# A change to a kernel

A Trainium2 kernel in raw Bass. Each change is traced through the code before it is run; then its result is given, and at the end why.

## The inputs

From the reference program:

~~~python
kernel_name = 'mk_xattn_ffn_d1_seqx_r4_9e4585'
~~~

The reference program's inputs, by name, type and shape:

~~~text
x: float32 [4, 512, 512]
ctx_1024: float32 [4, 512, 256]
L0_xattn_Wq: float32 [128, 256]
L0_xattn_bq: float32 [128]
L0_xattn_Wk: float32 [128, 256]
L0_xattn_bk: float32 [128]
L0_ffn_gate: float32 [8, 512]
L0_ffn_expert_bias: float32 [8]
L0_ffn_w1: float32 [8, 256, 512]
L0_ffn_w2: float32 [8, 512, 256]
L0_ffn_w3: float32 [8, 256, 512]
L0_ffn_shared_w1: float32 [256, 512]
L0_ffn_shared_w2: float32 [512, 256]
L0_ffn_shared_w3: float32 [256, 512]
~~~

## The kernel

This version passes the check below. Parts that the changes do not touch are left out, as marked.

~~~python
from contextlib import ExitStack
import concourse.bass as bass
from concourse import mybir
F32 = mybir.dt.float32
F32R = mybir.dt.float32r
BF16 = mybir.dt.bfloat16
I32 = mybir.dt.int32
U32 = mybir.dt.uint32
ALU = mybir.AluOpType
ACT = mybir.ActivationFunctionType
AX_X = mybir.AxisListType.X
P = 128
def build(nc, x, x_t, ctx_t, wq_t, wk_t, bq, bk, gate_t, bias, w13_t, w2_t, sw13_t, sw2_t, out):
    B, L, N = x.shape
    C = ctx_t.shape[1]
    D = wq_t.shape[1]
    E = w13_t.shape[0]
    HID = w2_t.shape[1]
    T = L // P
    G = B * T
    NC = N // P
    CC = C // P
    HC = HID // P
    TOPK = 2
    TILES = G * TOPK + E - 1
    EPS = 1e-5
    assert N == 512 and L == 512 and D == P and 2 * HID == 512
    x_rows = x.rearrange("b (t p) n -> b p t n", p=P)
    out_rows = out.rearrange("b (t p) n -> p (b t) n", p=P)
    xt_rows = x_t.rearrange("b (c p) l -> b p c l", p=P)
    ctx_rows = ctx_t.rearrange("b (c p) l -> b p c l", p=P)
    rows_x = nc.dram_tensor("rows_x", (TOPK * G * P, N), BF16, kind="Internal").ap()
    rows_x_out = rows_x.rearrange("(k g p) n -> p k g n", k=TOPK, p=P)
    slots_y = nc.dram_tensor("slots_y", (TILES * P, N), BF16, kind="Internal").ap()
    with ExitStack() as ctx:
        def sb(name, shape, dt=F32):
            return ctx.enter_context(nc.sbuf_tensor(name, shape, dt))
        def sem(name):
            return ctx.enter_context(nc.semaphore(name))
# ... lines 40 to 50 left out
        w2_sb = sb("w2_sb", [P, E, HC, N], BF16)
        wqk_sb = sb("wqk_sb", [P, 2, CC, D])
        bqk_sb = sb("bqk_sb", [P, 2])
        gate_sb = sb("gate_sb", [P, NC, E])
# ... lines 55 to 99 left out
        with ExitStack() as stage_a:
            xth_sb, xtl_sb, pth_sb, ptl_sb = (
                stage_a.enter_context(nc.sbuf_tensor(n, [P, NC, L], F32R)) for n in ("xth_sb", "xtl_sb", "pth_sb", "ptl_sb"))
            p_sb = stage_a.enter_context(nc.sbuf_tensor("p_sb", [P, T, L], F32))
# ... lines 104 to 110 left out
        SH_FIRST = HC * B - 1
        RING = 4
# ... lines 113 to 127 left out
        bank = [ctx.enter_context(nc.psum_tensor(f"bank{i}", [P, 512], F32)) for i in range(8)]
        S = bank[0:3]
        TR = bank[3:5]
        O = bank[5:7]
        GB = bank[7]
        SU = [[bank[0:2], bank[3:5]][n % 2] for n in range(SH_FIRST - 1)] + [bank[5:7], bank[0:2]]
        XE = bank[0:2]
        HE = bank[2:4]
        HT = [bank[4], bank[7]]
        YE = bank[5:7]
        SY = [bank[4], bank[7], bank[2], bank[3], bank[5], bank[6]]
        AHEAD = 4
        bqk_in, small_in, sw_in = (sem(n) for n in ("bqk_in", "small_in", "sw_in"))
        wqk_in = [sem(f"wqk_in{i}") for i in range(2)]
        xs_out = sem("xs_out")
        ctx_in = sem("ctx_in")
        xt_in = sem("xt_in")
        x_in = [sem(f"x_in{i}") for i in range(B)]
        w_in = sem("w_in")
        const_made, ident_made = sem("const_made"), sem("ident_made")
        proj_done, qk_ready, e_done = sem("proj_done"), sem("qk_ready"), sem("e_done")
        max_ready, exp_done, rinv_ready, pn_ready = (sem(n) for n in ("max_ready", "exp_done", "rinv_ready", "pn_ready"))
        tr_done = [sem(f"tr_done{i}") for i in range(2)]
        tr_out = [sem(f"tr_out{i}") for i in range(2)]
        plo_ready = [sem(f"plo_ready{i}") for i in range(2)]
        xhi_ready, xlo_ready = sem("xhi_ready"), sem("xlo_ready")
        pv_done, ln1_ready, xshift_ready, x1_ready, ln2_ready, xn_ready = (
            sem(n) for n in ("pv_done", "ln1_ready", "xshift_ready", "x1_ready", "ln2_ready", "xn_ready"))
        gate_done, zt_done, expz_ready, top_ready = (sem(n) for n in ("gate_done", "zt_done", "expz_ready", "top_ready"))
        xs_ready = [sem(f"xs_ready{k}") for k in range(TOPK)]
        dve_step = sem("dve_step")
        var1_ready, ln1_step, var2_ready, ln2_step = (
            sem(n) for n in ("var1_ready", "ln1_step", "var2_ready", "ln2_step"))
        zt_ready = sem("zt_ready")
        rank_done, table_ready, hi_ready, number_ready, lo_ready, turn_done, rows_ready = (
            sem(n) for n in ("rank_done", "table_ready", "hi_ready", "number_ready", "lo_ready", "turn_done", "rows_ready"))
        su_done, sg_ready, sh_ready, sd_done = (
            sem(n) for n in ("su_done", "sg_ready", "sh_ready", "sd_done"))
        swhi_ready, swlo_ready, xnhi_ready, xnlo_ready = (
            sem(n) for n in ("swhi_ready", "swlo_ready", "xnhi_ready", "xnlo_ready"))
        xe_in = [sem(f"xe_in{i}") for i in range(RING)]
        ye_out = [sem(f"ye_out{i}") for i in range(RING)]
        xtr_done, xet_ready, up_done, ge_ready, he_ready, htr_done, het_ready, down_done, ye_ready = (
            sem(n) for n in ("xtr_done", "xet_ready", "up_done", "ge_ready", "he_ready", "htr_done",
                             "het_ready", "down_done", "ye_ready"))
        gathered = [sem(f"gathered{g}") for g in range(G)]
        final_ready, stored = sem("final_ready"), sem("stored")
        def group_p(b):
            return 0 if b == 0 else 2 * b - 1
        def group_x(b):
            return min(2 * b + 2, 2 * B - 1)
        def used(group, t):
            return group * (T // 2) + t // 2 + 1
        def tr_bank(group, t):
            return S[t - 2] if group == group_p(B - 1) and t >= 2 else TR[t % 2]
        def split_before(group, t):
            groups_p = [group_p(b) for b in range(B)]
            return (T // 2) * sum(p < group for p in groups_p) + (t // 2 if group in groups_p else 0)
        block = ctx.enter_context(nc.Block())
        @block.sync
        def _(sp):
            def load_rows(b):
                if b >= 1:
                    sp.wait_ge(proj_done, 2 * b)
                sp.dma_start(ctx_sb[:, :, :], ctx_rows[b]).then_inc(ctx_in, 16)
                sp.dma_start(x_sb[:, b * T:(b + 1) * T, :], x_rows[b]).then_inc(x_in[b], 16)
            def load_xt(b):
                if b >= 1:
                    sp.wait_ge(xlo_ready, T * b)
                sp.dma_start(xt_sb[:, :, :], xt_rows[b]).then_inc(xt_in, 16)
            def store_rows(b):
                for k in range(TOPK):
                    sp.wait_ge(xs_ready[k], T * (b + 1))
                    sp.dma_start(rows_x_out[:, k, b * T:(b + 1) * T, :], xs_sb[:, k, :, :]).then_inc(xs_out, 16)
            sp.dma_start(wqk_sb[:, 0, :, :], wq_t.rearrange("(c p) d -> p c d", p=P)).then_inc(wqk_in[0], 16)
            load_rows(0)
            load_xt(0)
            sp.dma_start(gate_sb[:, :, :], gate_t.rearrange("(c p) e -> p c e", p=P)).then_inc(small_in, 16)
            sp.dma_start(bias_sb[:, :], bias).then_inc(small_in, 16)
            for b in range(1, B):
                load_rows(b)
                if b == B - 1:
                    store_rows(0)
                load_xt(b)
            sp.wait_ge(proj_done, 2 * B)
            sp.dma_start(sw2_sb, sw2_t.rearrange("(c p) n -> p c n", p=P)).then_inc(sw_in, 16)
            store_rows(1)
            sp.wait_ge(xlo_ready, T * B)
            sp.dma_start(sw13_sb, sw13_t.rearrange("(c p) n -> p c n", p=P)).then_inc(sw_in, 16)
            for b in range(2, B):
                store_rows(b)
            def store_tile(i, r):
                sp.wait_ge(ye_ready, i + 1)
                sp.dma_start(slots_y[bass.ds(i * P, P), :], ye_sb[:, r, :]).then_inc(ye_out[r], 16)
            with sp.Fori(0, TILES - 1, 2) as i:
                for r in range(2):
                    store_tile(i + r, r)
            store_tile(TILES - 1, 0)
            for g in range(G):
                sp.wait_ge(final_ready, g + 1)
                sp.dma_start(out_rows[:, g, :], x_sb[:, g, :]).then_inc(stored, 16)
            sp.wait_ge(stored, 16 * G)
        @block.gpsimd
        def _(pool):
            nc.gpsimd.memset(ident_f[:, :], 0.0).then_inc(const_made, 1)
            nc.gpsimd.memset(ident_b[:, :], 0.0).then_inc(const_made, 1)
            nc.gpsimd.memset(ones_b[:, :], 1.0).then_inc(const_made, 1)
            nc.gpsimd.memset(ones8[:, :], 1.0).then_inc(const_made, 1)
            nc.gpsimd.memset(mhalf[:, :], -0.5).then_inc(const_made, 1)
            nc.gpsimd.memset(chosen[:, :, :], 0.0).then_inc(const_made, 1)
            nc.gpsimd.iota(iota_e[:, :], [[1, E]], base=0, channel_multiplier=0,
                           allow_small_or_imprecise_dtypes=True).then_inc(const_made, 1)
            nc.gpsimd.iota(iota_t[:, :], [[1, TILES]], base=0, channel_multiplier=0,
                           allow_small_or_imprecise_dtypes=True).then_inc(const_made, 1)
            nc.gpsimd.iota(iota_lo[:, :], [[1, P]], base=0, channel_multiplier=0,
                           allow_small_or_imprecise_dtypes=True).then_inc(const_made, 1)
            nc.gpsimd.iota(iota_p[:, :], [[1, 1]], base=0, channel_multiplier=1,
                           allow_small_or_imprecise_dtypes=True).then_inc(const_made, 1)
            nc.gpsimd.iota(choice_no[:, :], [[1, TOPK * G]], base=0, channel_multiplier=0,
                           allow_small_or_imprecise_dtypes=True).then_inc(const_made, 1)
            pool.wait_ge(const_made, 11)
            nc.gpsimd.affine_select(out=ident_f[:, :], in_=ident_f[:, :], compare_op=ALU.not_equal, fill=1.0,
                                    base=0, pattern=[[-1, P]], channel_multiplier=1).then_inc(ident_made, 1)
            nc.gpsimd.affine_select(out=ident_b[:, :], in_=ident_b[:, :], compare_op=ALU.not_equal, fill=1.0,
                                    base=0, pattern=[[-1, P]], channel_multiplier=1).then_inc(ident_made, 1)
            nc.gpsimd.affine_select(out=before_b[:, :], in_=ones_b[:, :], compare_op=ALU.is_gt, fill=0.0,
                                    base=0, pattern=[[1, P]], channel_multiplier=-1).then_inc(ident_made, 1)
            def load_experts(lo, hi):
                for e in range(lo, hi):
                    pool.dma_start(w13_sb[:, e, :, :], w13_t[e].rearrange("(c p) n -> p c n", p=P)).then_inc(w_in, 16)
                    pool.dma_start(w2_sb[:, e, :, :], w2_t[e].rearrange("(c p) n -> p c n", p=P)).then_inc(w_in, 16)
            def layernorm_terms(b, stat, var, var_ready, rstd, shift, step, ready):
                g = slice(b * T, (b + 1) * T)
                pool.wait_ge(var_ready, b + 1)
                nc.gpsimd.tensor_tensor(rstd[:, g], var[:, g], mhalf[:, :], ALU.pow).then_inc(step, 1)
                pool.wait_ge(step, 2 * b + 1)
                nc.gpsimd.tensor_tensor(shift[:, g], stat[:, g, 0], rstd[:, g], ALU.mult).then_inc(step, 1)
                pool.wait_ge(step, 2 * b + 2)
                nc.gpsimd.tensor_scalar(shift[:, g], shift[:, g], -1.0, 1.0, ALU.mult, ALU.mult).then_inc(ready, 1)
            def shift_x(b):
                pool.wait_ge(ln1_ready, b + 1)
                for t in range(T):
                    g = b * T + t
                    nc.gpsimd.tensor_scalar(x_sb[:, g, :], x_sb[:, g, :], shift1[:, g:g + 1], 1.0,
                                            ALU.add, ALU.mult).then_inc(xshift_ready, 1)
            def normalise(b):
                pool.wait_ge(rinv_ready, b + 1)
                for t in range(T):
                    g = b * T + t
                    nc.gpsimd.tensor_scalar(p_sb[:, t, :], p_sb[:, t, :], rinv[:, g:g + 1], 1.0,
                                            ALU.mult, ALU.mult).then_inc(pn_ready, 1)
            def scale_rows(b):
                pool.wait_ge(top_ready, b + 1)
                if b >= 1:
                    pool.wait_ge(xs_out, 16 * TOPK * b)
                for t in range(T):
                    g = b * T + t
                    nc.gpsimd.tensor_scalar(xs_sb[:, 0, t, :], xn_sb[:, t, :], topscore[:, 0, g:g + 1], 1.0,
                                            ALU.mult, ALU.mult).then_inc(xs_ready[0], 1)
            def x_lo(b, lo, hi):
                for t in range(lo, hi):
                    cols = slice(t * P, (t + 1) * P)
                    pool.wait_ge(xhi_ready, b * T + t + 1)
                    nc.gpsimd.tensor_tensor(xtl_sb[:, :, cols], xt_sb[:, :, cols], xth_sb[:, :, cols].bitcast(F32),
                                            ALU.subtract).then_inc(xlo_ready, 1)
            def w_lo():
                for c in range(NC):
                    pool.wait_ge(swhi_ready, c + 1)
                    nc.gpsimd.tensor_tensor(swl_sb[:, c, :], sw13_sb[:, c, :], swh_sb[:, c, :].bitcast(F32),
                                            ALU.subtract).then_inc(swlo_ready, 1)
            def xn_lo(b):
                if b < 2:
                    pool.wait_ge(pv_done, G)
                else:
                    pool.wait_ge(su_done, HC * (b - 1))
                for c in range(NC):
                    pool.wait_ge(xnhi_ready, NC * b + c + 1)
                    nc.gpsimd.tensor_tensor(xnl_sb[:, b % 2, c, :], xnt_sb[:, c, b * L:(b + 1) * L],
                                            xnh_sb[:, b % 2, c, :].bitcast(F32), ALU.subtract).then_inc(xnlo_ready, 1)
# ... lines 307 to 311 left out
            for j in range(B):
                if j + 1 < B:
# ... lines 314 to 316 left out
                    x_lo(j + 1, 0, T - 1)
                else:
                    w_lo()
                if j >= 1:
# ... lines 321 to 341 left out
                pool.indirect_dma_start(
                    out=xe_sb[:, i % RING, :], out_offset=None,
                    in_=rows_x, in_offset=bass.IndirectOffsetOnAxis(ap=row_i[:, i:i + 1], axis=0),
                ).then_inc(xe_in[i % RING], 16)
            pool.wait_ge(down_done, TILES)
            pool.wait_ge(ye_out[0], 16 * ((TILES + 1) // 2))
            pool.wait_ge(ye_out[1], 16 * (TILES // 2))
            for g in range(G):
                for k in range(TOPK):
                    pool.indirect_dma_start(
                        out=yg_sb[:, k, g, :], out_offset=None,
                        in_=slots_y, in_offset=bass.IndirectOffsetOnAxis(ap=slot_i[:, k * G + g:k * G + g + 1], axis=0),
                    ).then_inc(gathered[g], 16)
        @block.scalar
        def _(act):
            def project_out(b, lo, hi):
                for i in range(lo, hi):
                    act.wait_ge(proj_done, 2 * b + i + 1)
                    if b >= 1:
                        act.wait_ge(e_done, T * b)
                    nc.scalar.activation(qk_sb[:, i, :], S[i][:, :], ACT.Identity,
                                         bias=bqk_sb[:, i:i + 1]).then_inc(qk_ready, 1)
            def exps(b):
                for t in range(T):
                    g = b * T + t
                    act.wait_ge(max_ready, g + 1)
                    if b >= 1:
                        act.wait_ge(tr_done[t % 2], used(group_p(b - 1), t))
                    nc.scalar.activation(p_sb[:, t, :], S[(2 + t) % 3][:, :], ACT.Exp,
                                         bias=negmax[:, g:g + 1],
                                         accum_out=rowsum[:, g:g + 1]).then_inc(exp_done, 1)
            def p_out(b, lo, hi):
                if b >= 1:
                    act.wait_ge(pv_done, T * b)
                for t in range(lo, hi):
                    act.wait_ge(tr_done[t % 2], used(group_p(b), t))
                    nc.scalar.activation(pth_sb[:, :, t * P:(t + 1) * P], tr_bank(group_p(b), t)[:, :].rearrange("p (c m) -> p c m", c=NC),
                                         ACT.Copy).then_inc(tr_out[t % 2], 1)
            def x_out(b):
                for t in range(0, T, 2):
                    g = b * T + t
                    act.wait_ge(tr_done[0], used(group_x(b), t))
                    nc.scalar.activation(xnt_sb[:, :, g * P:(g + 1) * P],
                                         TR[0][:, :].rearrange("p (c m) -> p c m", c=NC), ACT.Copy).then_inc(tr_out[0], 1)
            def gate_exp(b):
                act.wait_ge(gate_done, b + 1)
                if b >= 1:
                    act.wait_ge(zt_done, b)
                nc.scalar.activation(expzt[:, :], GB[0:E, :], ACT.Exp, scale=-1.0).then_inc(zt_ready, 1)
            def scale_rows(b, lo, hi):
                act.wait_ge(top_ready, b + 1)
                if b >= 1:
                    act.wait_ge(xs_out, 16 * TOPK * b)
                for t in range(lo, hi):
                    g = b * T + t
                    nc.scalar.activation(xs_sb[:, 1, t, :], xn_sb[:, t, :], ACT.Copy,
                                         scale=topscore[:, 1, g:g + 1]).then_inc(xs_ready[1], 1)
            act.dma_start(wqk_sb[:, 1, :, :], wk_t.rearrange("(c p) d -> p c d", p=P)).then_inc(wqk_in[1], 16)
            act.dma_start(bqk_sb[:, 0:1], bq).then_inc(bqk_in, 16)
            act.dma_start(bqk_sb[:, 1:2], bk).then_inc(bqk_in, 16)
            act.wait_ge(bqk_in, 32)
            def x_hi(b, lo, hi):
                for t in range(lo, hi):
                    cols = slice(t * P, (t + 1) * P)
                    if t == 0:
                        act.wait_ge(xt_in, 16 * (b + 1))
                    if b >= 1:
                        act.wait_ge(pv_done, (b - 1) * T + t + 1)
                    nc.scalar.activation(xth_sb[:, :, cols], xt_sb[:, :, cols], ACT.Copy).then_inc(xhi_ready, 1)
            def w_hi():
                act.wait_ge(sw_in, 32)
                for c in range(NC):
                    nc.scalar.activation(swh_sb[:, c, :], sw13_sb[:, c, :], ACT.Copy).then_inc(swhi_ready, 1)
            def xn_hi(b):
                if b < 2:
                    act.wait_ge(pv_done, G)
                else:
                    act.wait_ge(su_done, HC * (b - 1))
                if b == B - 1:
                    act.wait_ge(tr_out[1], used(group_x(b), T - 1))
                for c in range(NC):
                    nc.scalar.activation(xnh_sb[:, b % 2, c, :], xnt_sb[:, c, b * L:(b + 1) * L],
                                         ACT.Copy).then_inc(xnhi_ready, 1)
            project_out(0, 0, 2)
            exps(0)
            x_hi(0, 0, T)
            project_out(1, 0, 1)
            for j in range(B):
                p_out(j, 0, 2)
                if j >= 2 and j + 1 < B:
                    scale_rows(j - 2, 0, 2)
                if j == 0:
                    project_out(1, 1, 2)
                elif j + 1 < B:
                    project_out(j + 1, 0, 1)
                p_out(j, 2, T)
                if j >= 2:
                    scale_rows(j - 2, 2 if j + 1 < B else 0, T)
                if 1 <= j and j + 1 < B:
                    project_out(j + 1, 1, 2)
                if j >= 1:
                    x_hi(j, T - 1, T)
                if j + 1 < B:
                    exps(j + 1)
                if j >= 1:
                    x_out(j - 1)
                if j + 1 < B:
                    x_hi(j + 1, 0, 1)
                if j >= 1:
                    gate_exp(j - 1)
                if j + 1 < B:
                    x_hi(j + 1, 1, T - 1)
            w_hi()
            scale_rows(B - 2, 0, T)
            def shared_silu(lo, hi):
                for n in range(lo, hi):
                    act.wait_ge(su_done, n + 1)
                    if n >= 2:
                        act.wait_ge(sh_ready, n - 1)
                    nc.scalar.activation(sg_sb[n % 2], SU[n][0][:, :], ACT.Silu).then_inc(sg_ready, 1)
            xn_hi(0)
            shared_silu(0, 1)
            x_out(B - 1)
            xn_hi(1)
            shared_silu(1, 2)
            gate_exp(B - 1)
            xn_hi(2)
            shared_silu(2, 3)
            scale_rows(B - 1, 0, T)
            shared_silu(3, 4)
            xn_hi(3)
            shared_silu(4, SH_FIRST)
            def silu(i, r):
                act.wait_ge(up_done, i + 1)
                nc.scalar.activation(ge_sb[:, r, :], HE[r][:, 0:HID], ACT.Silu).then_inc(ge_ready, 1)
            def het_out(i, r):
                act.wait_ge(htr_done, i + 1)
                nc.scalar.activation(het_sb[:, r, :], HT[r][:, 0:HID // 2].bitcast(BF16), ACT.Copy).then_inc(het_ready, 1)
            def ye_copy(i, r, stores):
                act.wait_ge(down_done, i + 1)
                if stores is not None:
                    act.wait_ge(ye_out[r], stores)
                nc.scalar.activation(ye_sb[:, r, :], YE[r][:, :], ACT.Copy).then_inc(ye_ready, 1)
            silu(0, 0)
            for i in range(3):
                silu(i + 1, (i + 1) % 2)
                het_out(i, i % 2)
                if i >= 1:
                    ye_copy(i - 1, (i + 1) % 2, None)
            with act.Fori(3, TILES - 4, 8) as i:
                for u in range(8):
                    n, r = i + u, (3 + u) % 2
                    silu(n + 1, 1 - r)
                    het_out(n, r)
                    ye_copy(n - 1, 1 - r, 8 * i - 8 + 16 * (u // 2))
            for i in range(TILES - 4, TILES + 1):
                if i + 1 < TILES:
                    silu(i + 1, (i + 1) % 2)
                if i < TILES:
                    het_out(i, i % 2)
                ye_copy(i - 1, (i + 1) % 2, 16 * ((i - 1) // 2))
            shared_silu(SH_FIRST, HC * B)
        @block.vector
        def _(dve):
            steps = [0]
            def step(ins):
                steps[0] += 1
                ins.then_inc(dve_step, 1)
                dve.wait_ge(dve_step, steps[0])
            def ln1(b):
                dve.wait_ge(x_in[b], 16)
                for t in range(T):
                    ins = nc.vector.bn_stats(stat6[:, 0, t, :], x_sb[:, b * T + t, :])
                step(ins)
                for t in range(T):
                    ins = nc.vector.bn_aggr(stat1[:, b * T + t, :], stat6[:, 0, t, :])
                step(ins)
                g = slice(b * T, (b + 1) * T)
                nc.vector.tensor_scalar(var1[:, g], stat1[:, g, 1], EPS, None, ALU.add).then_inc(var1_ready, 1)
            def maxes(b):
                for t in range(T):
                    g = b * T + t
                    dve.wait_ge(e_done, g + 1)
                    nc.vector.reduce_max(negmax[:, g:g + 1], S[(2 + t) % 3][:, :], AX_X, negate=True).then_inc(max_ready, 1)
            def sums(b):
                dve.wait_ge(exp_done, T * (b + 1))
                g = slice(b * T, (b + 1) * T)
                nc.vector.reciprocal(rinv[:, g], rowsum[:, g]).then_inc(rinv_ready, 1)
            def p_out(b, lo, hi):
                if b >= 1:
                    dve.wait_ge(pv_done, T * b)
                for t in range(lo, hi):
                    cols = slice(t * P, (t + 1) * P)
                    bank_p = tr_bank(group_p(b), t)[:, :].rearrange("p (c m) -> p c m", c=NC)
                    dve.wait_ge(tr_out[t % 2], used(group_p(b), t))
                    nc.vector.tensor_tensor(ptl_sb[:, :, cols], bank_p, pth_sb[:, :, cols].bitcast(F32),
                                            ALU.subtract).then_inc(plo_ready[t % 2], 1)
            def x_out(b):
                for t in range(1, T, 2):
                    g = b * T + t
                    dve.wait_ge(tr_done[1], used(group_x(b), t))
                    nc.vector.tensor_copy(xnt_sb[:, :, g * P:(g + 1) * P],
                                          TR[1][:, :].rearrange("p (c m) -> p c m", c=NC)).then_inc(tr_out[1], 1)
# ... lines 545 to 572 left out
            def ln2(b):
                dve.wait_ge(ln2_ready, b + 1)
                if b >= 1:
                    for i in range(2):
                        dve.wait_ge(tr_done[i], used(group_x(b - 1), T - 1))
                    for k in range(TOPK):
                        dve.wait_ge(xs_ready[k], T * b)
                for t in range(T):
                    g = b * T + t
                    nc.vector.tensor_scalar(xn_sb[:, t, :], x_sb[:, g, :], rstd2[:, g:g + 1], shift2[:, g:g + 1],
                                            ALU.mult, ALU.add).then_inc(xn_ready, 1)
            def x1(b, lo, hi):
                for t in range(lo, hi):
                    g = b * T + t
                    dve.wait_ge(xshift_ready, g + 1)
                    dve.wait_ge(pv_done, g + 1)
                    nc.vector.scalar_tensor_tensor(x_sb[:, g, :], O[t % 2][:, :], rstd1[:, g:g + 1], x_sb[:, g, :],
                                                   ALU.mult, ALU.add).then_inc(x1_ready, 1)
                    dve.wait_ge(x1_ready, g + 1)
                    step(nc.vector.bn_stats(stat6[:, 1, t, :], x_sb[:, g, :]))
                    step(nc.vector.bn_aggr(stat2[:, g, :], stat6[:, 1, t, :]))
                if hi < T:
                    return
                g = slice(b * T, (b + 1) * T)
# ... lines 597 to 601 left out
            for j in range(B):
# ... lines 603 to 616 left out
                if j >= 1:
                    x_out(j - 1)
                if j == B - 1:
                    x1(j, 0, 1)
# ... lines 621 to 627 left out
            x1(B - 1, 2, T)
            def shared_gate(lo, hi):
                for n in range(lo, hi):
                    dve.wait_ge(sg_ready, n + 1)
                    nc.vector.tensor_tensor(sh_sb[n // HC][:, n % HC, :], sg_sb[n % 2], SU[n][1][:, :],
                                            ALU.mult).then_inc(sh_ready, 1)
            ln2(B - 1)
            x_out(B - 1)
            dve.wait_ge(xnlo_ready, NC)
            shared_gate(0, 1)
# ... lines 638 to 659 left out
            CH = TOPK * G
# ... lines 661 to 677 left out
            def xet_out(i, r):
                dve.wait_ge(xtr_done, i + 1)
                nc.vector.tensor_copy(xet_sb[:, r, :], XE[r][:, 0:N // 2].bitcast(BF16)).then_inc(xet_ready, 1)
            def gated(i, r):
                dve.wait_ge(ge_ready, i + 1)
                nc.vector.tensor_tensor(he_sb[:, r, :], ge_sb[:, r, :], HE[r][:, HID:2 * HID],
                                        ALU.mult).then_inc(he_ready, 1)
            xet_out(0, 0)
            xet_out(1, 1)
            shared_gate(SH_FIRST - 1, SH_FIRST)
            gated(0, 0)
            for i in range(4):
                xet_out(i + 2, i % 2)
                gated(i + 1, (i + 1) % 2)
            with dve.Fori(4, TILES - 3, 8) as i:
                for u in range(8):
                    xet_out(i + (u + 2), u % 2)
                    gated(i + (u + 1), (u + 1) % 2)
            xet_out(TILES - 1, 0)
            gated(TILES - 2, 1)
            gated(TILES - 1, 0)
            shared_gate(SH_FIRST, HC * B)
            for g in range(G):
                dve.wait_ge(sd_done, g + 1)
                nc.vector.tensor_tensor(x_sb[:, g, :], x_sb[:, g, :], SY[g % len(SY)][:, :], ALU.add).then_inc(final_ready, 1)
        @block.tensor
        def _(pe):
            def project(b, lo, hi):
                pe.wait_ge(ctx_in, 16 * (b + 1))
                for i in range(lo, hi):
                    if b == 0:
                        pe.wait_ge(wqk_in[i], 16)
                    if b >= 1:
                        pe.wait_ge(exp_done, T * (b - 1) + 2 + i)
                    for c in range(CC):
                        mm = nc.tensor.matmul(S[i][:, :], wqk_sb[:, i, c, :], ctx_sb[:, c, :],
                                              start=(c == 0), stop=(c == CC - 1))
                    mm.then_inc(proj_done, 1)
            def energies(b):
                pe.wait_ge(qk_ready, 2 * b + 2)
                for t in range(T):
                    g = b * T + t
                    if g >= 3 and t == 0:
                        pe.wait_ge(exp_done, T * b)
                    if t == 3:
                        pe.wait_ge(exp_done, g - 2)
                    nc.tensor.matmul(S[(2 + t) % 3][:, :], qk_sb[:, 0, t * P:(t + 1) * P], qk_sb[:, 1, :],
                                     start=True, stop=True).then_inc(e_done, 1)
            def transposes(group, t, src):
                n = used(group, t)
                in_s = tr_bank(group, t) is not TR[t % 2]
                if in_s:
                    pe.wait_ge(exp_done, G)
                if n >= 2 and not in_s:
                    pe.wait_ge(tr_out[t % 2], n - 1)
                if split_before(group, t) >= 1 and not in_s:
                    pe.wait_ge(plo_ready[t % 2], split_before(group, t))
                for c in range(NC):
                    mm = nc.tensor.transpose(tr_bank(group, t)[:, c * P:(c + 1) * P], src[:, c * P:(c + 1) * P], ident_f[:, :])
                mm.then_inc(tr_done[t % 2], 1)
            def p_transpose(b, lo, hi):
                for t in range(lo, hi):
                    pe.wait_ge(pn_ready, b * T + t + 1)
                    transposes(group_p(b), t, p_sb[:, t, :])
            def x_transpose(b):
                for t in range(T):
                    pe.wait_ge(xn_ready, b * T + t + 1)
                    transposes(group_x(b), t, xn_sb[:, t, :])
            def gate(b):
                if b == 0:
                    pe.wait_ge(small_in, 32)
                for i in range(2):
                    pe.wait_ge(tr_out[i], used(group_x(b), T - 1))
                if b >= 1:
                    pe.wait_ge(expz_ready, b)
                for c in range(NC):
                    mm = nc.tensor.matmul(GB[0:E, :], gate_sb[:, c, :], xnt_sb[:, c, b * L:(b + 1) * L],
                                          start=(c == 0), stop=(c == NC - 1))
                mm.then_inc(gate_done, 1)
            def gate_turn(b):
                pe.wait_ge(zt_ready, b + 1)
                for t in range(T):
                    mm = nc.tensor.transpose(GB[:, t * E:(t + 1) * E], expzt[:, t * P:(t + 1) * P], ident_f[0:E, 0:E])
                mm.then_inc(zt_done, 1)
            def attend(b, lo, hi):
                if lo == 0:
                    for i in range(2):
                        pe.wait_ge(tr_out[i], used(group_p(b), T - 1))
                        pe.wait_ge(plo_ready[i], (T // 2) * (b + 1))
                for t in range(lo, hi):
                    g = b * T + t
                    if g >= 2:
                        pe.wait_ge(x1_ready, g - 1)
                    pe.wait_ge(xlo_ready, g + 1)
                    cols = slice(t * P, (t + 1) * P)
                    for c in range(NC):
                        nc.tensor.matmul(O[t % 2][:, :], xth_sb[:, c, cols], ptl_sb[:, c, :], start=(c == 0), stop=False)
                        nc.tensor.matmul(O[t % 2][:, :], xth_sb[:, c, cols], pth_sb[:, c, :], start=False, stop=False)
                        mm = nc.tensor.matmul(O[t % 2][:, :], xtl_sb[:, c, cols], pth_sb[:, c, :],
                                              start=False, stop=(c == NC - 1))
                    mm.then_inc(pv_done, 1)
            project(0, 0, 2)
            pe.wait_ge(ident_made, 3)
            energies(0)
            project(1, 0, 1)
            p_transpose(0, 0, 2)
            for j in range(B):
                if j == 0:
                    project(1, 1, 2)
                    p_transpose(j, 2, T)
                elif j + 1 < B:
                    project(j + 1, 0, 1)
                    p_transpose(j, 2, T)
                    project(j + 1, 1, 2)
                if j + 1 < B:
                    energies(j + 1)
                attend(j, 0, 1)
                if j >= 1:
                    x_transpose(j - 1)
                attend(j, 1, 2)
                if j >= 1:
                    gate(j - 1)
                attend(j, 2, 3)
                if j >= 1:
                    gate_turn(j - 1)
                if j + 1 < B:
                    p_transpose(j + 1, 0, 2 if j + 2 < B else T)
                attend(j, 3, T)
            def ranks():
                pe.wait_ge(top_ready, B)
                ranks_ps = GB[:, 0:(G + 1) * E].rearrange("p (g e) -> p g e", e=E)
                nc.tensor.matmul(ranks_ps, before_b[:, :], chosen[:, :, :], start=True, stop=False)
                for g in range(G):
                    mm = nc.tensor.matmul(ranks_ps[:, g + 1:G + 1, :], ones_b[:, :],
                                          chosen[:, g:g + 1, :].broadcast_to([P, G - g, E]),
                                          start=False, stop=(g == G - 1))
                mm.then_inc(rank_done, 1)
            def shared_up(n, lo=0, hi=2 * NC):
                b, m = divmod(n, HC)
                if lo == 0 and 2 <= n < SH_FIRST - 1:
                    pe.wait_ge(sh_ready, n - 1)
                if n == 1:
                    pe.wait_ge(swlo_ready, NC)
                for at in range(lo, hi):
                    i, c = divmod(at, NC)
                    cols = slice(i * HID + m * P, i * HID + (m + 1) * P)
                    if n == 0:
                        mm = nc.tensor.matmul(SU[n][i][:, :], sw13_sb[:, c, cols], xnt_sb[:, c, b * L:(b + 1) * L],
                                              start=(c == 0), stop=(c == NC - 1))
                        continue
                    if i == 0:
                        pe.wait_ge(xnlo_ready, NC * b + c + 1)
                    nc.tensor.matmul(SU[n][i][:, :], swh_sb[:, c, cols], xnl_sb[:, b % 2, c, :], start=(c == 0), stop=False)
                    nc.tensor.matmul(SU[n][i][:, :], swh_sb[:, c, cols], xnh_sb[:, b % 2, c, :], start=False, stop=False)
                    mm = nc.tensor.matmul(SU[n][i][:, :], swl_sb[:, c, cols], xnh_sb[:, b % 2, c, :],
                                          start=False, stop=(c == NC - 1))
                if hi == 2 * NC:
                    mm.then_inc(su_done, 1)
            def shared_down(g):
                b, t = divmod(g, T)
                if t == 0:
                    pe.wait_ge(sh_ready, HC * (b + 1))
                if g >= len(SY):
                    pe.wait_ge(final_ready, g + 1 - len(SY))
                for m in range(HC):
                    nc.tensor.matmul(SY[g % len(SY)][:, :], sh_sb[b][:, m, t * P:(t + 1) * P], sw2_sb[:, m, :],
                                     start=(m == 0), stop=False)
            def add_rows(g):
                pe.wait_ge(gathered[g], 16 * TOPK)
                for k in range(TOPK):
                    mm = nc.tensor.matmul(SY[g % len(SY)][:, :], ident_b[:, :], yg_sb[:, k, g, :],
                                          start=False, stop=(k == TOPK - 1))
                mm.then_inc(sd_done, 1)
            def turn_list():
                pe.wait_ge(number_ready, 1)
                for c in range(TOPK * G):
                    if c % 8 == 0:
                        pe.wait_ge(lo_ready, c // 8 + 1)
                    mm = nc.tensor.matmul(GB[:, 0:2 * TILES].rearrange("p (v h) -> p v h", v=2), lo_sb[:, c // 8, c % 8, :],
                                          hi_sb[:, c, 0:2, :], start=(c == 0), stop=(c == TOPK * G - 1))
                mm.then_inc(turn_done, 1)
            pe.wait_ge(sw_in, 32)
            shared_up(0)
            x_transpose(B - 1)
            for i in range(2):
                pe.wait_ge(tr_out[i], used(group_x(B - 1), T - 1))
            shared_up(1)
            gate(B - 1)
            shared_up(2)
            gate_turn(B - 1)
            shared_up(3)
            ranks()
            for n in range(4, SH_FIRST - 1):
                shared_up(n)
            turn_list()
            def x_tile(r, loaded):
                pe.wait_ge(xe_in[r], loaded)
                for c in range(NC):
                    mm = nc.tensor.transpose(XE[r % 2][:, c * P // 2:(c + 1) * P // 2].bitcast(BF16),
                                             xe_sb[:, r, c * P:(c + 1) * P], ident_b[:, :])
                mm.then_inc(xtr_done, 1)
            def up(i, r, e):
                pe.wait_ge(xet_ready, i + 1)
                for c in range(NC):
                    mm = nc.tensor.matmul(HE[r][:, :], xet_sb[:, r, c * P:(c + 1) * P],
                                          w13_sb[:, bass.ds(e, 1), c, :], start=(c == 0), stop=(c == NC - 1))
                mm.then_inc(up_done, 1)
            def h_turn(i, r):
                pe.wait_ge(he_ready, i + 1)
                for m in range(HC):
                    mm = nc.tensor.transpose(HT[r][:, m * P // 2:(m + 1) * P // 2].bitcast(BF16),
                                             he_sb[:, r, m * P:(m + 1) * P], ident_b[:, :])
                mm.then_inc(htr_done, 1)
            def down(i, r, e):
                pe.wait_ge(het_ready, i + 1)
                for m in range(HC):
                    mm = nc.tensor.matmul(YE[r][:, :], het_sb[:, r, m * P:(m + 1) * P],
                                          w2_sb[:, bass.ds(e, 1), m, :], start=(m == 0), stop=(m == HC - 1))
                mm.then_inc(down_done, 1)
            def experts(i, n):
                regs = [expert_regs[x] for x in range(n)]
                pe.load(regs, table_i[0:1, bass.ds(i, n)])
                return [pe.snap(x, min_val=0, max_val=E - 1) for x in regs]
            UNROLL = 8
            expert_regs = [pe.alloc_register(f"expert{x}") for x in range(UNROLL + 2)]
            pe.wait_ge(w_in, 32 * E)
            first = 3
            shared_up(SH_FIRST - 1, 0, 2 * NC - 1)
            pe.wait_ge(sh_ready, SH_FIRST - 1)
            x_tile(0, 16)
            shared_up(SH_FIRST - 1, 2 * NC - 1, 2 * NC)
            x_tile(1, 16)
            pe.wait_ge(table_ready, 1)
            es = experts(0, first + 1)
            up(0, 0, es[0])
            pe.wait_ge(xet_ready, 1)
            x_tile(2, 16)
            for i in range(first):
                if i >= 1:
                    pe.wait_ge(he_ready, i)
                up(i + 1, (i + 1) % 2, es[i + 1])
# ... lines 919 to 938 left out
            for i in range(last, TILES + 1):
# ... lines 940 to 942 left out
                if i + 3 < TILES:
                    pe.wait_ge(xet_ready, i + 2)
                    x_tile((i + 3) % RING, 16 * ((i + 3) // RING + 1))
                else:
                    if i + 3 == TILES:
                        pe.wait_ge(xet_ready, TILES)
                    shared_up(SH_FIRST, i + 3 - TILES, i + 4 - TILES)
                pe.wait_ge(ye_ready, i - 2)
                down(i - 1, (i - 1) % 2, es[i - last])
                if i < TILES:
                    h_turn(i, i % 2)
            shared_up(SH_FIRST, 4, 2 * NC)
            pe.wait_ge(ye_ready, TILES)
            for g in range(G + AHEAD):
# ... lines 957 to 960 left out
_OUTS = [((4, 512, 512), "float32")]
def kernel(x, ctx_1024, L0_xattn_Wq, L0_xattn_bq, L0_xattn_Wk, L0_xattn_bk, L0_ffn_gate, L0_ffn_expert_bias,
# ... lines 963 to 966 left out
    def turned(a):
        return np.swapaxes(np.asarray(a), -1, -2)
    arrays = {
        "x": x,
        "x_t": turned(x),
        "ctx_t": turned(ctx_1024),
        "wq_t": turned(L0_xattn_Wq),
        "wk_t": turned(L0_xattn_Wk),
        "bq": np.asarray(L0_xattn_bq).reshape(-1, 1),
# ... lines 976 to 985 left out
    args = [nc.dram_tensor(n, a.shape, mybir.dt.from_np(a.dtype), kind="ExternalInput").ap() for n, a in arrays.items()]
    shape, dtype = _OUTS[0]
    args.append(nc.dram_tensor("out_dram", shape, mybir.dt.from_np(np.dtype(dtype)), kind="ExternalOutput").ap())
# ... lines 989 to 992 left out
~~~

## The check

Each version is built for the chip and then run in the instruction-level simulator with its race detector on. The run must end, and the outputs must be finite and agree with the reference within bounds. A version can fail by a data race, a semaphore race, a deadlock, NaN or inf, wrong values, a read of memory that it has not written, or a refusal by the build. The simulator fills memory that was never written with NaN and refuses most reads of bytes that still belong to an earlier tile. The race detector takes semaphore waits and drains, with what follows from them, as order. Queue order serves between TensorE's matmuls and transposes, except in the row-tile case below; on another engine it does not order a compute instruction's write after an earlier compute instruction's read, whatever the distance. It also counts as data races, when nothing orders them, two engines on one PSUM bank and 32-partition quadrant, reads included; two matmuls from different row tiles of one tiling mode into one bank and quadrant; and two Pool instructions in which different Q7 cores both read or both write the same 16 partitions, the cores being counted from each operand's start partition. A wait on an engine's compute instruction covers its earlier compute instructions. Most reads of SBUF or PSUM bytes last written under another tensor's name are refused, padding included.

## Change 1, to the kernel above

~~~diff
--- before.py
+++ after.py
@@ -199,7 +199,6 @@
                 for k in range(TOPK):
                     sp.wait_ge(xs_ready[k], T * (b + 1))
                     sp.dma_start(rows_x_out[:, k, b * T:(b + 1) * T, :], xs_sb[:, k, :, :]).then_inc(xs_out, 16)
-            sp.dma_start(wqk_sb[:, 0, :, :], wq_t.rearrange("(c p) d -> p c d", p=P)).then_inc(wqk_in[0], 16)
             load_rows(0)
             load_xt(0)
             sp.dma_start(gate_sb[:, :, :], gate_t.rearrange("(c p) e -> p c e", p=P)).then_inc(small_in, 16)
@@ -396,6 +395,7 @@
                     g = b * T + t
                     nc.scalar.activation(xs_sb[:, 1, t, :], xn_sb[:, t, :], ACT.Copy,
                                          scale=topscore[:, 1, g:g + 1]).then_inc(xs_ready[1], 1)
+            act.dma_start(wqk_sb[:, 0, :, :], wq_t.rearrange("(c p) d -> p c d", p=P)).then_inc(wqk_in[0], 16)
             act.dma_start(wqk_sb[:, 1, :, :], wk_t.rearrange("(c p) d -> p c d", p=P)).then_inc(wqk_in[1], 16)
             act.dma_start(bqk_sb[:, 0:1], bq).then_inc(bqk_in, 16)
             act.dma_start(bqk_sb[:, 1:2], bk).then_inc(bqk_in, 16)
@@ -430,15 +430,11 @@
                 p_out(j, 0, 2)
                 if j >= 2 and j + 1 < B:
                     scale_rows(j - 2, 0, 2)
-                if j == 0:
-                    project_out(1, 1, 2)
-                elif j + 1 < B:
-                    project_out(j + 1, 0, 1)
+                if j + 1 < B:
+                    project_out(j + 1, 0 if j >= 1 else 1, 2)
                 p_out(j, 2, T)
                 if j >= 2:
                     scale_rows(j - 2, 2 if j + 1 < B else 0, T)
-                if 1 <= j and j + 1 < B:
-                    project_out(j + 1, 1, 2)
                 if j >= 1:
                     x_hi(j, T - 1, T)
                 if j + 1 < B:
@@ -460,8 +456,8 @@
                         act.wait_ge(sh_ready, n - 1)
                     nc.scalar.activation(sg_sb[n % 2], SU[n][0][:, :], ACT.Silu).then_inc(sg_ready, 1)
             xn_hi(0)
+            x_out(B - 1)
             shared_silu(0, 1)
-            x_out(B - 1)
             xn_hi(1)
             shared_silu(1, 2)
             gate_exp(B - 1)
@@ -739,8 +735,8 @@
                 for t in range(lo, hi):
                     pe.wait_ge(pn_ready, b * T + t + 1)
                     transposes(group_p(b), t, p_sb[:, t, :])
-            def x_transpose(b):
-                for t in range(T):
+            def x_transpose(b, lo, hi):
+                for t in range(lo, hi):
                     pe.wait_ge(xn_ready, b * T + t + 1)
                     transposes(group_x(b), t, xn_sb[:, t, :])
             def gate(b):
@@ -759,42 +755,41 @@
                 for t in range(T):
                     mm = nc.tensor.transpose(GB[:, t * E:(t + 1) * E], expzt[:, t * P:(t + 1) * P], ident_f[0:E, 0:E])
                 mm.then_inc(zt_done, 1)
-            def attend(b, lo, hi):
+            def attend(b, lo, hi, c_lo=0, c_hi=NC):
                 if lo == 0:
                     for i in range(2):
                         pe.wait_ge(tr_out[i], used(group_p(b), T - 1))
                         pe.wait_ge(plo_ready[i], (T // 2) * (b + 1))
                 for t in range(lo, hi):
                     g = b * T + t
-                    if g >= 2:
+                    if g >= 2 and c_lo == 0:
                         pe.wait_ge(x1_ready, g - 1)
                     pe.wait_ge(xlo_ready, g + 1)
                     cols = slice(t * P, (t + 1) * P)
-                    for c in range(NC):
+                    for c in range(c_lo, c_hi):
                         nc.tensor.matmul(O[t % 2][:, :], xth_sb[:, c, cols], ptl_sb[:, c, :], start=(c == 0), stop=False)
                         nc.tensor.matmul(O[t % 2][:, :], xth_sb[:, c, cols], pth_sb[:, c, :], start=False, stop=False)
                         mm = nc.tensor.matmul(O[t % 2][:, :], xtl_sb[:, c, cols], pth_sb[:, c, :],
                                               start=False, stop=(c == NC - 1))
-                    mm.then_inc(pv_done, 1)
+                    if c_hi == NC:
+                        mm.then_inc(pv_done, 1)
             project(0, 0, 2)
             pe.wait_ge(ident_made, 3)
             energies(0)
             project(1, 0, 1)
             p_transpose(0, 0, 2)
             for j in range(B):
-                if j == 0:
-                    project(1, 1, 2)
+                if j + 1 < B:
+                    project(j + 1, 0 if j >= 1 else 1, 2)
                     p_transpose(j, 2, T)
-                elif j + 1 < B:
-                    project(j + 1, 0, 1)
-                    p_transpose(j, 2, T)
-                    project(j + 1, 1, 2)
-                if j + 1 < B:
                     energies(j + 1)
                 attend(j, 0, 1)
                 if j >= 1:
-                    x_transpose(j - 1)
-                attend(j, 1, 2)
+                    x_transpose(j - 1, 0, 2)
+                attend(j, 1, 2, 0, NC // 2)
+                if j >= 1:
+                    x_transpose(j - 1, 2, T)
+                attend(j, 1, 2, NC // 2, NC)
                 if j >= 1:
                     gate(j - 1)
                 attend(j, 2, 3)
@@ -857,8 +852,11 @@
                                           hi_sb[:, c, 0:2, :], start=(c == 0), stop=(c == TOPK * G - 1))
                 mm.then_inc(turn_done, 1)
             pe.wait_ge(sw_in, 32)
-            shared_up(0)
-            x_transpose(B - 1)
+            shared_up(0, 0, 5)
+            x_transpose(B - 1, 0, 2)
+            shared_up(0, 5, 7)
+            x_transpose(B - 1, 2, T)
+            shared_up(0, 7, 2 * NC)
             for i in range(2):
                 pe.wait_ge(tr_out[i], used(group_x(B - 1), T - 1))
             shared_up(1)
~~~

### Trace

1. The hunks, in order. (a) SP loses the load of `wqk_sb[:, 0]` (`wqk_in[0]`). (b) ACT gains it, ahead of its own `wqk_sb[:, 1]` load. (c) ACT's loop does `project_out(j+1, 0 or 1, 2)` in one call before `p_out(j, 2, T)`. (d) ACT's `x_out(B - 1)` moves ahead of `shared_silu(0, 1)`. (e) PE's `x_transpose` takes `lo, hi`. (f) `attend` takes `c_lo, c_hi`. PE's loop projects both halves before `p_transpose(j, 2, T)` and interleaves `x_transpose(j-1)` with the two halves of `attend(j, 1, 2)`. (g) `shared_up(0)` is cut at 5 and 7, with `x_transpose(B-1)` in the gaps.

2. Constants: B=4, T=4, G=16, NC=4, HC=2, SH_FIRST=7. `group_p` gives 0, 1, 3, 5. `group_x` gives 2, 4, 6, 7. TR is banks 3 and 4, O is banks 5 and 6, S is banks 0 to 2, and `SU[0]` is banks 0 and 1.

3. Hunks a and b. Does anyone lose the arrival of `wqk_sb[:, 0]`? PE still does `pe.wait_ge(wqk_in[i], 16)` for i=0 and 1. Each semaphore has one DMA adding 16, so neither wait can be met by the other load. ACT may issue plain DMAs, as the Trainium skill's DMA page states (HWDGE on SP and ACT). The destination halves are disjoint, and SP's remaining loads do not touch them. ACT waits for nothing before issuing. Closed.

4. Hunk c with PE's projection order. For j=1 PE runs `project(2, 0, 2)`. It waits `ctx_in` 48, then `exp_done` 4+2=6 for i=0 and 7 for i=1. `exps(1)` reads bank (2+t)%3: t=1 reads S[0] (count 6), t=2 reads S[1] (count 7). So each projection follows the last reader of its bank, and DVE's `reduce_max` of that bank precedes the exp through `max_ready`. ACT finished `exps(1)` in its iteration 0, so the wait is met without PE's later work.

5. Can the merge deadlock? ACT in iteration 1: `p_out(1,0,2)`, then `project_out(2,0,2)`, which waits `proj_done` 5 and 6 and `e_done` 8. PE has already issued p_transpose(1,0,2), `attend(0,3,T)` and both projections before it needs anything from ACT's `p_out(1,2,T)`. `e_done` 8 comes from `energies(1)` in PE's iteration 0. PE's next `p_transpose(1, 2, T)` needs `tr_out` and `plo_ready` of t=0 and 1, which follow ACT's `p_out(1,0,2)`, ahead of the projections. ACT's `p_out(1,2,T)` then finds its transposes. No cycle.

6. For j=2, ACT has `scale_rows(0,0,2)` in front, as it did ahead of the earlier i=0 projection; PE's `project(3,0)` does not wait on it. `ctx_in` 64 was already needed by i=0 at the same place, so i=1 asks no new load. SP's `load_rows(3)` needs `proj_done` 6, complete after iteration 1. For j=0 the call is `project(1, 1, 2)` on both engines, matching the earlier `project(1,0,1)`. For j=3 neither engine projects, and `p_transpose(3, 0, T)` ran in iteration 2. `qk_ready` counts 2 per batch, and `energies` waits 2b+2. Good.

7. Hunk f, the split accumulation. `attend(j,1,2,0,2)` issues c=0 and 1 into bank 6: start only at c=0 with `ptl_sb`, and no stop. `attend(j,1,2,2,4)` issues c=2 and 3 with start false and stop at c=3's last matmul. Do the transposes between clear the bits of bank 6? They write `tr_bank(group_x, t)`, which for groups 2, 4, 6 is TR, banks 3 and 4. The Trainium skill's PSUM page says a zero region is the single bank that holds the output, so bank 6 keeps its partial sum.

8. `pv_done` increments only when `c_hi == NC`, so once per t: 16 in all, and counts such as `pv_done` jT+2 still mean the whole product. The x1 guard `g >= 2 and c_lo == 0` is skipped in the second half; may DVE be reading bank 6 then? The first half waited `x1_ready` >= g-1, and the next x1 on that bank waits `pv_done` g+1, which the second half itself supplies. Nobody reads between. `x_hi` overwriting `xth_sb` waits the same `pv_done`, hence after both halves.

9. Does the first half, now in front of `x_transpose(j-1, 2, T)`, ask for something that comes only after those transposes? For j=1, t=1, g=5: `x1_ready` 4 and `xlo_ready` 6. `x1_ready` 4 is batch 0's last x1, which ln2(0) needs before `xn_ready` 1, and PE has passed that in x_transpose(0,0,2). `xlo_ready` 6 comes from `x_lo(1, 0, 3)` in Pool's iteration 0, fed by ACT's `x_hi(1,0,1)` and `x_hi(1,1,3)` in iteration 0; their `pv_done` needs are 1 to 3. All are behind PE. For j=3, g=13: `x1_ready` 12 and `xlo_ready` 14, by the same sources two batches on.

10. `x_transpose(0, 2, T)` at t=2: group 2, `used` 6, so it waits `tr_out[0]` >= 5, which ACT's `x_out(0)` t=0 gives. ACT reaches it after `x_hi(1,3,4)` (`pv_done` 4) and `exps(2)` (`energies(2)`, already issued). `pv_done` is 5 there, the same as when the transposes were undivided. DVE's `x_out` t=1 needs `tr_done[1]` 5, issued before the half. The DVE lines before it are left out, but PE withholds nothing it formerly supplied. No cycle arises.

11. Hunks d and g. PE: at=0..4 fills bank 0 (c 0 to 3) and starts bank 1 (at=4, c=0). Transposes t=0, 1 of group 7 go to banks 3 and 4, waiting `tr_out` 14 and `plo_ready` 8. Then at=5, 6; transposes t=2, 3 wait `tr_out` 15; then at=7 with `su_done`. The wait for `tr_out[0]` 15 needs ACT's `x_out(3)` t=0 before `su_done` 1 exists. Would ACT sit in `shared_silu(0)` on `su_done` 1? Hunk d moved `x_out(B - 1)` in front, so it does not. On DVE, `ln2(B - 1)` and `x_out(B - 1)` already precede `shared_gate(0, 1)`. ACT's `xn_hi(0)` needs only `pv_done` 16.

12. `xn_ready` 13 needs `ln2(3)`, hence `xs_ready[1]` 12 from ACT's `scale_rows(B - 2, 0, T)`, ahead of `xn_hi(0)`. Good. ACT's t=2 `x_out` waits `tr_done[0]` 16, issued before at=7.

13. Conflicts in the tail. While PE writes banks 0 and 1, ACT and DVE read banks 3 and 4 in `x_out`, not banks 0 and 1. The earlier readers of S[0] and S[1] (`p_out(3)` at t=2, 3) were waited on in `attend(3,0,1)` by `tr_out` and `plo_ready`. `shared_up(0)` reads batch 0 columns of `xnt_sb`, while `x_out(3)` writes columns 1536 to 2047. `shared_up(1)` writes banks 3 and 4 after the `tr_out` 16 waits. The silu reads bank 0 after `su_done` 1, once both banks are finished.

14. Every call of `x_transpose` in the printed code carries its bounds, and each `mm` is assigned before use. The riskiest new access is the pair of final transposes inside `shared_up(0)`, which needs ACT's copy first; `x_out(B - 1)` before `shared_silu(0, 1)` closes it. The forecast is that it passes, with slight doubt left by DVE and Pool lines left out.

Verdict before the run: it passes the check (chance of passing: 94 in 100).

### Result

The version passed the check.

## Why change 1 passed

A near version deadlocked:

~~~text
DeadlockException: Deadlock detected!
simulate(): machine quiescent with 18 timeline(s) still parked — deadlock:
  core 0 I-1400: parked on SemWait { wait: SyncWait { sync_type: semaphore, id: 123, ant_name: Some("tr_done1"), wait_mode: sem_ge_imm, wait_value: Some(16), wait_reg: None }, receive_overhead_ns: 7 }
  core 0 I-2193: parked on SemWait { wait: SyncWait { sync_type: semaphore, id: 124, ant_name: Some("tr_out0"), wait_mode: sem_ge_imm, wait_value: Some(15), wait_reg: None }, receive_overhead_ns: 12 }
[cut]
~~~

From that version to this one:

~~~diff
--- before.py
+++ after.py
@@ -457,6 +457,6 @@
                     nc.scalar.activation(sg_sb[n % 2], SU[n][0][:, :], ACT.Silu).then_inc(sg_ready, 1)
             xn_hi(0)
+            x_out(B - 1)
             shared_silu(0, 1)
-            x_out(B - 1)
             xn_hi(1)
             shared_silu(1, 2)
~~~

The easiest place to break is PE's stream right after its loop over `j`, where the last `x_transpose` calls now sit inside `shared_up(0)`. PE runs `shared_up(0, 0, 5)`, `x_transpose(B - 1, 0, 2)`, `shared_up(0, 5, 7)`, `x_transpose(B - 1, 2, T)`, and only then `shared_up(0, 7, 2 * NC)`, which carries the increment of `su_done`. For t=2 of group 7, `used` is 16, so PE waits for `tr_out[0]` at 15. ACT's `x_out(B - 1)` supplies that count, after `tr_done[0]` reaches 15.

In this version `x_out(B - 1)` stands before `shared_silu(0, 1)`, so ACT copies the t=0 transpose without needing `su_done`. In the near version the order is reversed: ACT first waits for `su_done` at 1, while PE holds that increment behind `tr_out[0]` at 15.

The message fits. The park on `tr_out0` with value 15 is likely PE before the t=2 transpose. The park on `tr_done1` with value 16 is likely DVE's `x_out` at t=3, whose transpose follows on PE. ACT's own park is cut from the message. The rule comes from the code: each engine takes its waits in stream order, and each wait's increment must be reachable without that wait.

On a chip. No chip run of this version is shown, and a pass in the simulator leaves that open.

The trace in hindsight. The forecast was right. Step 11 decided it: it found that PE needs `tr_out[0]` at 15 before `su_done` reaches 1, and that ACT's moved `x_out(B - 1)` supplies it. The near version's run confirms this dependency. Step 10 leaned on DVE lines that are left out, and step 14 kept a doubt about left-out DVE and Pool lines. The pass settles those doubts for the simulator: no cycle or race was reported. The split accumulation in steps 7 and 8 also came through the check, and its bank argument rests on the Trainium skill's PSUM page.

To carry over. When transposes are moved inside a group of matmuls that signals only at its end, check that every engine that must drain those transposes does so before it waits for that group's signal.
